# A change to a kernel

A Trainium2 kernel in raw Bass. Each change is traced through the code before it is run; then its result is given, and at the end why.

## The inputs

From the reference program:

~~~python
kernel_name = 'mk_decoder_preln_d2_seqx_r8_7d42bb'
~~~

The reference program's inputs, by name, type and shape:

~~~text
x: float32 [2, 512, 128]
ctx_1024: float32 [2, 77, 128]
L0_attn_Wq: float32 [128, 128]
L0_attn_bq: float32 [128]
L0_attn_Wk: float32 [128, 128]
L0_attn_bk: float32 [128]
L0_attn_Wv: float32 [128, 128]
L0_attn_bv: float32 [128]
L0_attn_Wo: float32 [128, 128]
L0_attn_bo: float32 [128]
L0_attn_sample_idx: int32 [256]
L0_xattn_Wq: float32 [128, 128]
L0_xattn_bq: float32 [128]
L0_xattn_Wk: float32 [128, 128]
L0_xattn_bk: float32 [128]
L0_xattn_Wv: float32 [128, 128]
L0_xattn_bv: float32 [128]
L0_xattn_Wo: float32 [128, 128]
L0_xattn_bo: float32 [128]
L0_ffn_router_weight: float32 [16, 128]
L0_ffn_e_bias: float32 [16]
L0_ffn_gate_w: float32 [16, 64, 128]
L0_ffn_up_w: float32 [16, 64, 128]
L0_ffn_down_w: float32 [16, 128, 64]
L0_ffn_sh_gate_w: float32 [128, 128]
L0_ffn_sh_up_w: float32 [128, 128]
L0_ffn_sh_down_w: float32 [128, 128]
L1_attn_w_r: float32 [128, 128]
L1_attn_w_k: float32 [128, 128]
L1_attn_w_v: float32 [128, 128]
L1_attn_w_g: float32 [128, 128]
L1_attn_w_o: float32 [128, 128]
L1_attn_time_maa_k: float32 [128]
L1_attn_time_maa_v: float32 [128]
L1_attn_time_maa_r: float32 [128]
L1_attn_time_maa_g: float32 [128]
L1_attn_time_decay: float32 [16]
L1_attn_time_faaaa: float32 [16]
L1_attn_ln_g: float32 [128]
L1_attn_ln_b: float32 [128]
L1_xattn_W_q: float32 [128, 128]
L1_xattn_b_q: float32 [128]
L1_xattn_W_k: float32 [128, 128]
L1_xattn_b_k: float32 [128]
L1_xattn_W_v: float32 [128, 128]
L1_xattn_b_v: float32 [128]
L1_xattn_W_o: float32 [128, 128]
L1_xattn_b_o: float32 [128]
L1_ffn_router_w: float32 [4, 128]
L1_ffn_rn_g: float32 [128]
L1_ffn_rn_b: float32 [128]
L1_ffn_w1: float32 [4, 128, 256]
L1_ffn_ln_g: float32 [4, 256]
L1_ffn_ln_b: float32 [4, 256]
L1_ffn_w2: float32 [4, 256, 128]
L1_ffn_on_g: float32 [128]
L1_ffn_on_b: float32 [128]
~~~

## The kernel

This version passes the check below. Parts that the changes do not touch are left out, as marked.

~~~python
from contextlib import ExitStack
import concourse.bass as bass
from concourse import mybir
ALU = mybir.AluOpType
ACT = mybir.ActivationFunctionType
AXX = mybir.AxisListType.X
F32 = mybir.dt.float32
BF16 = mybir.dt.bfloat16
F32R = mybir.dt.float32r
I32 = mybir.dt.int32
U32 = mybir.dt.uint32
P = 128
D = 128
B, S = 2, 512
T = B * S
NT = T // P
CB = S // P
# ... lines 18 to 21 left out
G = H // 4
# ... lines 23 to 30 left out
NM = 9
# ... lines 32 to 35 left out
COLS = ["a_bq", "a_bk", "x0_bq", "x0_bk", "x1_bq", "x1_bk", "maa_k", "maa_v", "maa_r", "maa_g",
        "td", "rn_g", "rn_b", "hn_g", "hn_b"]
COL = {n: i for i, n in enumerate(COLS)}
NCOL = len(COLS) + 16
# ... lines 40 to 44 left out
def build(nc, x, sidx, consts, small, selx, bdx, cols, rows, wa, wb, ctxt, wm, rw, wr, tdrow, urow, w1, w2, rwf, ebias, out):
    with ExitStack() as ctx:
        def sb(name, shape, dt=F32):
            return ctx.enter_context(nc.sbuf_tensor(name, shape, dt))
        made = {}
        def s(name):
            if name not in made:
                made[name] = ctx.enter_context(nc.semaphore(name))
            return made[name]
        ps = ctx.enter_context(nc.psum_tensor("ps", [P, 8, 512], F32))
# ... lines 55 to 66 left out
        colsb = sb("colsb", [P, NCOL])
# ... lines 68 to 70 left out
        wm_sb = sb("wm_sb", [P, 3 * NM * P])
# ... lines 72 to 81 left out
        def col(n):
            return colsb[:, COL[n]:COL[n] + 1]
        def row(n):
            return rowsb[:, ROW[n] * P:(ROW[n] + 1) * P]
        def w(n):
            for names, t in ((WA, wa_sb), (WB, wb_sb), (WR, wr_sb)):
                if n in names:
                    i = names.index(n)
                    return t[:, i * P:(i + 1) * P]
        x_tm = sb("x_tm", [P, NT, D])
        xn_tm = sb("xn_tm", [P, NT, D])
        xnT = sb("xnT", [P, B, S + 1])
        KT = sb("KT", [P, B, S])
        V_tm = sb("V_tm", [P, NT, D])
        attnT = sb("attnT", [P, B, S])
# ... lines 97 to 108 left out
        Qh_f, Qh = sb2("Qh", [P, B, S])
        Ql_f, Ql = sb2("Ql", [P, B, S])
        Qp_f, Qp = sb2("Qp", [P, G, T])
# ... lines 112 to 122 left out
        mneg = sb("mneg", [P, B, S], F32R)
# ... lines 124 to 133 left out
        def xnchunk(c):
            return xnT[:, c // CB, 1 + (c % CB) * P:1 + (c % CB + 1) * P]
# ... lines 136 to 172 left out
        QTx = Qh_f
        NPT = 12
        PTx = [aux[:, i * S:(i + 1) * S] for i in range(8)] + [big[:, 4096 + i * S:4096 + (i + 1) * S] for i in range(4)]
        rsx = big[:, 6144:6656]
        NAT_BANK = ((0, 2, 6, 0, 2, 6, 0, 2), (6, 4, 6, 4, 6, 4, 6, 4))
# ... lines 178 to 186 left out
        rank = sb("rank", [P, NT, E])
        den = sb("den", [P, NT])
        comb = bd_f[:, 2560:3584].rearrange("p (c q n) -> p c q n", c=NT, q=4)
        combT = aux[:, 3072:4096].rearrange("p (b n) -> p b n", b=B)
        pairsel = sb("pairsel", [P, 2 * P])
        hs = [Qp_f[:, i // 2, (i % 2) * S:(i % 2 + 1) * S] for i in range(8)] + [bd_f[:, 0:S]] + \
# ... lines 193 to 200 stand in the diff
        Rw = aux[:, 0:1024].rearrange("p (b n) -> p b n", b=B)
        Ktm = aux[:, 1024:2048].rearrange("p (c n) -> p c n", c=NT)
        GT = aux[:, 2048:3072].rearrange("p (b n) -> p b n", b=B)
        Vx = big[:, 0:4096].rearrange("p (i h n) -> p i h n", i=2, h=H)
        gv = sb("gv", [P, B, CB * H])
        gn = sb("gn", [P, B, CB * H])
# ... lines 207 to 213 left out
        hn = [t.rearrange("p (c n) -> p c n", n=FE * FH) for t in
              (big[:, 0:4096], Wtab[:, :, :].rearrange("p h n -> p (h n)"),
               Qp_f[:, :, :].rearrange("p g t -> p (g t)")[:, 0:2 * FE * FH])]
# ... lines 217 to 232 left out
        def _(sp):
# ... lines 234 to 240 left out
            sp.dma_start(colsb[:, :], cols).then_inc(s("in_attn"), 16)
# ... lines 242 to 251 left out
            sp.dma_start(wr_sb[:, :], wr).then_inc(s("in_last"), 16)
            sp.dma_start(rw_sb[:, E:E + FE], rwf).then_inc(s("in_last"), 16)
            sp.wait_ge(s("x_up"), NT)
            sp.dma_start(sel_sb, selx).then_inc(s("in_sel"), 16)
            for b in range(B):
                sp.wait_ge(s(f"dn_ps{b}"), NM)
# ... lines 258 to 263 left out
        def wait_x(eng, k, c):
            if k == 0:
                eng.wait_ge(s(f"x_in{c // CB}"), 16)
            else:
                eng.wait_ge(s("x_up"), NT * (k - 1) + c + 1)
        @block.tensor
        def _(pe):
            mm, tr = nc.tensor.matmul, nc.tensor.transpose
            def keep_warm(n, bank):
                for _ in range(n):
                    mm(ps[:, bank, :], const16[:, 0:P], const16[:, 0:512], start=True, stop=True)
            def turn_batch(k, b, bank):
                for j in range(CB):
                    pe.wait_ge(s("xn"), NT * k + CB * b + j + 1)
                    i = tr(ps[:, bank, j * P:(j + 1) * P], xn_tm[:, CB * b + j, :], ident)
                i.then_inc(s("xnT_ps"), 1)
            def ln_transpose(k, sem="xn", out_sem="xnT_ps", bank=6):
                for b in range(B):
                    for j in range(CB):
                        pe.wait_ge(s(sem), NT * k + CB * b + j + 1)
                        i = tr(ps[:, bank + b, j * P:(j + 1) * P], xn_tm[:, CB * b + j, :], ident)
                    i.then_inc(s(out_sem), 1)
            pe.wait_ge(s("filled"), 1)
            keep_warm(24, 0)
            pe.wait_ge(s("in_first"), 16 * 3)
            ln_transpose(0)
# ... lines 290 to 298 left out
            for b in range(B):
                pe.wait_ge(s("xnT"), b + 1)
                mm(ps[:, 4 + b, :], w("a_q"), xnT[:, b, 1:S + 1], start=True, stop=True).then_inc(s("a_q_ps"), 1)
            for b in range(B):
                mm(ps[:, b, :], w("a_k"), xnT[:, b, 1:S + 1], start=True, stop=True).then_inc(s("a_k_ps"), 1)
# ... lines 304 to 308 left out
            def pre_groups():
                for i, (l, kind) in enumerate(PRE_ORDER):
# ... lines 311 to 393 left out
            for b in range(B):
                for c in range(CB):
                    mm(ps[:, 2, b * P:(b + 1) * P], inv_s, V_tm[:, CB * b + c, :], start=(c == 0), stop=(c == CB - 1))
                for c in range(CB):
                    i = mm(ps[:, 2, 256 + b:257 + b], V_tm[:, CB * b + c, :], inv_s[:, 0:1], start=(c == 0),
# ... lines 399 to 411 left out
            for n in range(NG + 3):
# ... lines 413 to 427 left out
                if 0 <= m < NG:
# ... lines 429 to 431 left out
                    for c in range(CB):
                        i = mm(ps[:, 4 + m % 2, 0:32], PTa[:, m % 2, c * P:(c + 1) * P],
                               V_tm[:, CB * b + c, 32 * g:32 * g + 32], start=(c == 0), stop=(c == CB - 1))
# ... lines 435 to 448 left out
            def context(l, k):
                L = f"x{l}"
                keep_warm(8, 2)
                ln_transpose(k)
                keep_warm(3, 2)
                for b in range(B):
                    pe.wait_ge(s("xnT"), 2 * k + b + 1)
                    mm(ps[:, 4 + b, :], w(f"{L}_q"), xnT[:, b, 1:S + 1], start=True, stop=True).then_inc(s("x_q_ps"), 1)
# ... lines 457 to 459 left out
                def natural(b, r):
                    j, u = r // 2, r % 2
                    bank, done = NAT_BANK[b][r], 16 * l + 8 * b
# ... lines 463 to 473 left out
                    for v in range(2):
                        rows = slice(32 * (2 * u + v), 32 * (2 * u + v) + 32)
                        mm(ps[:, bank + v, 0:4 * NC], QTx[rows, b, j * P:(j + 1) * P], Kbd[rows, l, b, 0:4 * NC],
# ... lines 477 to 534 left out
                    if c < 2:
                        values(0, c + 1)
                values(1, 0)
                values(1, 1)
                output_half(0, 0)
                output_half(0, 1)
# ... lines 541 to 546 stand in the diff
                b, i = n // NM, n % NM
                g, u = GU_BANK[moe_pair(n)]
                pe.wait_ge(s("xnT"), 2 * 2 + b + 1 if n < 5 else 2 * 2 + 2)
                if n >= 6:
                    pe.wait_ge(s("m_h1"), n - 2)
                elif n in (2, 3, 4):
                    pe.wait_ge(s("m_h1"), n - 1)
                mm(ps[:, g, :], wm_sb[:, i * P:(i + 1) * P], xnT[:, b, 1:S + 1], start=True,
                   stop=True).then_inc(s("g_ps"), 1)
                mm(ps[:, u, :], wm_sb[:, (NM + i) * P:(NM + i + 1) * P], xnT[:, b, 1:S + 1], start=True,
# ... lines 557 to 567 left out
            def down(b, i):
                n = NM * b + i
                if i < NM - 1:
                    pe.wait_ge(s("m_h2"), b * (NM - 1) + i + 1)
                else:
                    pe.wait_ge(s("m_h1"), NM * B)
                for c in range(CB):
                    r = mm(ps[:, 6 + b, c * P:(c + 1) * P], hs[n][:, c * P:(c + 1) * P],
                           wm_sb[:, (2 * NM + i) * P:(2 * NM + i + 1) * P], start=(i == NM - 1 and c == 0),
                           stop=(i == NM - 2), skip_group_check=True)
                r.then_inc(s(f"dn_ps{b}"), 1)
            keep_warm(6, 2)
            output_half(1, 0)
            turn_batch(2, 0, 3)
# ... lines 582 to 587 left out
            turn_batch(2, 1, 7)
            gate_up(4)
            pe.wait_ge(s("xnT"), 2 * 2 + 2)
# ... lines 591 to 601 left out
            for n in range(13, B * NM):
# ... lines 603 to 606 left out
            down(0, NM - 1)
            for i in range(3):
                down(0, i)
            for m in range(4, 8):
                expand(m)
            for i in range(3, 7):
                down(0, i)
            for m in range(8, 12):
                expand(m)
            down(0, 7)
            down(1, NM - 1)
            for i in range(3):
# ... lines 619 to 664 stand in the diff
                pe.wait_ge(s("r_kt"), b + 1)
                for q in range(4):
                    rows = slice(32 * q, 32 * q + 32)
                    if c >= 1:
                        pe.wait_ge(s("r_p"), 4 * (c - 1) + q + 1)
                    mm(ps[:, q, :], KTr[rows, b, ts], Rbd[rows, b, :, ts], start=True, stop=True).then_inc(s("r_s_ps"), 1)
            def r_state(c):
                if c % CB < CB - 1:
                    pe.wait_ge(s("r_kv"), 2 * (c // CB) + 2)
                    pe.wait_ge(s("r_vt"), c // CB + 1)
                    if c >= 1:
                        pe.wait_ge(s("um"), c - c // CB)
                    mm(ps[:, 5, 0:P], Ktm[:, c, :], V_tm[:, c, :], start=True, stop=True).then_inc(s("u_st_ps"), 1)
# ... lines 678 to 704 left out
                           ident, start=True, stop=True)
                i.then_inc(s("r_sp_ps"), 1)
            def r_output(b):
                pe.wait_ge(s("r_yg"), b + 1)
                pe.wait_ge(s("r_g"), B)
                pe.wait_ge(s("um"), B * (CB - 1))
# ... lines 711 to 723 stand in the diff
                    r_out(c - 1)
                if c == 1:
                    r_project_rows(1)
                if c in (2, 3):
                    r_project_g(c - 2)
                if c < NT:
# ... lines 730 to 741 left out
            def f_hidden(c):
                pe.wait_ge(s("xnT"), 2 * 5 + c // CB + 1)
# ... lines 744 to 775 left out
            keep_warm(6, 2)
            output_half(1, 0)
            turn_batch(5, 0, 3)
# ... lines 779 to 783 left out
            turn_batch(5, 1, 5)
            f_hidden(3)
            pe.wait_ge(s("rwgb"), 2)
            pe.wait_ge(s("xnT"), 2 * 5 + 2)
# ... lines 788 to 802 left out
        def _(act):
            A = nc.scalar.activation
            def copy_batch(k, b, bank):
                act.wait_ge(s("xnT_ps"), 2 * k + b + 1)
                A(xnT[:, b, 1:S + 1], ps[:, bank, :], ACT.Copy).then_inc(s("xnT"), 1)
            def ln_copy(k):
                for b in range(B):
                    if k == 0 and b == 0:
                        act.wait_ge(s("filled"), 2)
                    act.wait_ge(s("xnT_ps"), 2 * k + b + 1)
                    A(xnT[:, b, 1:S + 1], ps[:, 6 + b, :], ACT.Copy).then_inc(s("xnT"), 1)
            ln_copy(0)
            for b in range(B):
                act.wait_ge(s("xsamp_ps"), b + 1)
                A(xsamp[:, b, :], ps[:, b, 0:NS], ACT.Copy).then_inc(s("xsamp"), 1)
            act.wait_ge(s("in_attn"), 16 * 3)
            for b in range(B):
                act.wait_ge(s("ks_ps"), b + 1)
                A(KsT[:, b, :], ps[:, 2 + b, 0:NS], ACT.Identity, bias=col("a_bk")).then_inc(s("ks"), 1)
            for b in range(B):
                act.wait_ge(s("ks"), b + 1)
                A(Ksh[:, b, :], KsT[:, b, :], ACT.Copy).then_inc(s("ksh"), 1)
            for b in range(B):
                act.wait_ge(s("a_q_ps"), b + 1)
                A(QT[:, b, :], ps[:, 4 + b, :], ACT.Identity, bias=col("a_bq")).then_inc(s("a_q"), 1)
                act.wait_ge(s("a_q"), b + 1)
                A(Qh[:, b, :], QT[:, b, :], ACT.Copy).then_inc(s("a_qh"), 1)
            act.wait_ge(s("in_first"), 16 * 3)
            def key_blocks(m):
                act.wait_ge(s("a_kp_ps"), m + 1)
                for v in range(2):
# ... lines 834 to 836 left out
                    for j in range(4):
                        i = A(bda[:, u % 4, j, :], ps[:, 7, v * NS:(v + 1) * NS], ACT.Copy, scale=quad[:, j:j + 1])
                    i.then_inc(s("a_bd"), 1)
            def query_rows(m):
                act.wait_ge(s("a_pk_ps"), m + 1)
                A(Qp[:, m % G, (m // G) * S:(m // G + 1) * S], ps[:, 6, :], ACT.Copy).then_inc(s("a_qp"), 1)
            key_blocks(0)
            query_rows(0)
            for b in range(B):
                act.wait_ge(s("a_k_ps"), b + 1)
                A(KT[:, b, :], ps[:, b, :], ACT.Identity, bias=col("a_bk")).then_inc(s("a_k"), 1)
            def pre_copies():
                for i, (l, kind) in enumerate(PRE_ORDER):
                    act.wait_ge(s("pre_ps"), i + 1)
                    if kind == "k":
                        act.wait_ge(s("bkm"), 2)
                        src = ps[:, 6, 0:B * NCP].rearrange("p (b n) -> p b n", b=B)[:, :, 0:NC]
                        for j in range(4):
                            r = A(Kbd[:, l, :, j * NC:(j + 1) * NC], src, ACT.Identity, scale=gm[:, j:j + 1], bias=bkm[:, l, j:j + 1])
                    else:
                        r = A(Vst[0:CW, l, kind, :, :], ps[0:CW, 6, 0:3 * P].rearrange("p (c n) -> p c n", c=3), ACT.Copy)
# ... lines 858 to 860 left out
            for n in range(B * G * CB):
# ... lines 862 to 868 left out
                elif n in QROWS_AT:
                    b = QROWS_AT.index(n)
                    act.wait_ge(s("a_qt_ps"), b + 1)
                    A(Qh[:, b, :], ps[:, 6, :], ACT.Copy).then_inc(s("a_qth"), 1)
                if n == 5:
                    act.wait_ge(s("in_ctx"), 16 * 9)
                    A(lamr[:, :], tdr[:, :], ACT.Exp).then_inc(s("lam"), 1)
                    A(lamc[:, 0:1], col("td"), ACT.Exp).then_inc(s("lam"), 1)
                if n == 13:
                    act.wait_ge(s("lam_ok"), 4)
                    A(rpow[:, :], trow, ACT.Exp, scale=lamc[:, 1:2]).then_inc(s("tabs"), 1)
                    A(kpow[:, :], lamr[:, :], ACT.Exp, scale=ncol).then_inc(s("tabs"), 1)
                    A(w128, lamc[:, 1:2], ACT.Exp, scale=float(P)).then_inc(s("tabs"), 1)
                if n == 21:
                    act.wait_ge(s("gap"), 1)
# ... lines 884 to 889 stand in the diff
            for n in range(B * G + 1):
                if n < B * G:
                    act.wait_ge(s("nb"), n + 1)
                    if n >= 2:
                        act.wait_ge(s("pta_ps"), n - 1)
                    A(Pa[:, n % 2, :], ps[:, n % 2, :], ACT.Exp, bias=nb[:, n:n + 1], scale=ASCALE,
                      accum_out=rsum[:, n:n + 1]).then_inc(s("a_exp"), 1)
                m = n - 1
                if m >= 0:
# ... lines 899 to 901 left out
                    A(PTa[:, m % 2, :], ps[:, 2 + m % 2, :], ACT.Copy).then_inc(s("pta"), 1)
            for b in range(B):
                act.wait_ge(s("ao_ps"), b + 1)
                A(attnT[:, b, :], ps[:, 6 + b, :], ACT.Identity, bias=Vmc[:, b:b + 1]).then_inc(s("a_at"), 1)
            def context(l, k):
                L = f"x{l}"
                ln_copy(k)
                for b in range(B):
                    act.wait_ge(s("x_q_ps"), 2 * l + b + 1)
                    A(QTx[:, b, :], ps[:, 4 + b, :], ACT.Identity, bias=col(f"{L}_bq")).then_inc(s("x_qt"), 1)
                def negative_max(b):
                    act.wait_ge(s("x_mt_ps"), 2 * l + b + 1)
                    A(mneg[:, b, :], ps[:, MAX_BANK[b], :], ACT.Copy, scale=-1.0).then_inc(s("x_mneg"), 1)
                if l == 0:
                    act.wait_ge(s("in_sel"), 16)
                    for q in range(4):
                        i = A(pairsel[32 * q:32 * q + E, :].rearrange("p (v n) -> p v n", v=2),
                              sel_sb[0:E, :].rearrange("p (v q n) -> p v q n", v=2, q=4)[:, :, q, :], ACT.Copy)
                    i.then_inc(s("selx"), 1)
                negative_max(0)
                for n in range(24):
# ... lines 923 to 926 left out
                    A(PTx[n % NPT][0:CW, :], ps[0:CW, n % 4, :], ACT.Exp, scale=ASCALE).then_inc(s("x_exp"), 1)
# ... lines 928 to 934 left out
            copy_batch(2, 0, 3)
            for n in range(4):
                silu(n)
            copy_batch(2, 1, 7)
            silu(4)
            act.wait_ge(s("rl_ps"), 1)
            A(sg[:, :, :].rearrange("p c e -> p (c e)"), ps[:, 4, 0:NT * E], ACT.Exp, scale=-1.0).then_inc(s("m_en"), 1)
            for n in range(5, 13):
                silu(n)
            for b in range(B):
                act.wait_ge(s("cT_ps"), b + 1)
# ... lines 946 to 952 stand in the diff
                for j in range(4):
                    i = A(Rbd[:, b, j, ts], ps[:, 4, ts], ACT.Copy, scale=gm[:, j:j + 1])
                i.then_inc(s("rbd"), 1)
            def r_keys(b):
                act.wait_ge(s("r_pj_ps"), 4 * b + 2)
# ... lines 958 to 964 stand in the diff
                A(GT[:, b, :], ps[:, 4, :], ACT.Silu).then_inc(s("r_g"), 1)
            def r_sum(b):
                act.wait_ge(s("y_ps"), 4 * CB * (b + 1))
                A(yc[:, b, :], ps[:, 6 + b, :], ACT.Copy).then_inc(s("r_y"), 1)
            def r_deviation(b):
                act.wait_ge(s("r_var"), b + 1)
                A(gn[:, b, :], gv[:, b, :], ACT.Sqrt).then_inc(s("r_sd"), 1)
            act.wait_ge(s("in_last"), 16 * 2)
            A(rwgb[:, 0:FE], rw_sb[:, E:E + FE], ACT.Copy, scale=col("rn_g")).then_inc(s("rwgb"), 1)
            A(rwgb[:, FE:2 * FE], rw_sb[:, E:E + FE], ACT.Copy, scale=col("rn_b")).then_inc(s("rwgb"), 1)
            act.wait_ge(s("gm"), 1)
            r_blocks(0, 0)
# ... lines 977 to 982 stand in the diff
            r_values(1)
            r_gates(0)
            r_gates(1)
            r_sum(0)
            r_deviation(0)
# ... lines 988 to 990 left out
            copy_batch(5, 0, 3)
            copy_batch(5, 1, 5)
            def f_norm(c):
                act.wait_ge(s("f_st"), c + 1)
                for e in range(FE - 1):
                    if e == 2:
                        act.wait_ge(s("f_hv"), c + 1)
                    A(hn[c][:, e * FH:(e + 1) * FH], ps[:, HB[c % 3] + e // 2, (e % 2) * FH:(e % 2 + 1) * FH],
                      ACT.Identity, scale=frs[:, c, e:e + 1], bias=fnm[:, c, e:e + 1]).then_inc(s("f_hn"), 1)
            def f_relu(b, q):
# ... lines 1001 to 1003 left out
                A(hidT[:, q, :], ps[:, 4 + (8 * b + q) % 2, :], ACT.Relu, scale=colsb[:, len(COLS) + q:len(COLS) + q + 1],
                  bias=colsb[:, len(COLS) + 8 + q:len(COLS) + 9 + q]).then_inc(s("f_hT"), 1)
# ... lines 1006 to 1018 left out
        def _(dve):
# ... lines 1020 to 1025 left out
            def ln_stats(k, b):
                cs = range(CB * b, CB * b + CB)
                for c in cs:
                    wait_x(dve, k, c)
                    i = V.bn_stats(st[:, c, :], x_tm[:, c, :])
                link(i)
                for c in cs:
                    i = V.bn_aggr(mv[:, c, :], st[:, c, :])
                link(i)
                V.tensor_scalar(veps[:, CB * b:CB * b + CB], mv[:, CB * b:CB * b + CB, 1], 1e-5, None,
                                ALU.add).then_inc(s("veps"), 1)
            def ln_norm(k, b):
                dve.wait_ge(s("rstd"), 2 * k + b + 1)
                for c in range(CB * b, CB * b + CB):
                    V.tensor_scalar(xn_tm[:, c, :], x_tm[:, c, :], mv[:, c, 0:1], rstd[:, c:c + 1],
                                    ALU.subtract, ALU.mult).then_inc(s("xn"), 1)
            def add_residual(bank, b, sem, ops):
                dve.wait_ge(s(ops), b + 1)
                cs = slice(CB * b, CB * b + CB)
                V.tensor_tensor(x_tm[:, cs, :], ps[:, bank, :].rearrange("p (c d) -> p c d", c=CB), x_tm[:, cs, :],
                                ALU.add).then_inc(s(sem), CB)
            ln_stats(0, 0)
            dve.wait_ge(s("in_first"), 16 * 3)
            V.tensor_reduce(gm[:, :], hmask.rearrange("p (g j) -> p j g", g=G), AXX, ALU.add).then_inc(s("gm"), 1)
            dve.wait_ge(s("gm"), 1)
            V.tensor_copy(indT[:, 0:4 * NC].rearrange("p (j n) -> p j n", j=4),
                          gm[:, :].unsqueeze(2).broadcast_to([P, 4, NC])).then_inc(s("gm"), 1)
# ... lines 1053 to 1056 left out
            ln_stats(0, 1)
            ln_norm(0, 0)
            ln_norm(0, 1)
            for b in range(B):
                dve.wait_ge(s("ksh"), b + 1)
                V.tensor_tensor(Ksl[:, b, :], KsT[:, b, :], Ksh[:, b, :].bitcast(F32), ALU.subtract).then_inc(s("ksl"), 1)
            for b in range(B):
                dve.wait_ge(s("a_qh"), b + 1)
                V.tensor_tensor(Ql[:, b, :], QT[:, b, :], Qh[:, b, :].bitcast(F32), ALU.subtract).then_inc(s("a_ql"), 1)
            dve.wait_ge(s("in_attn"), 16 * 3)
            for l in range(2):
                V.tensor_scalar(bkm[:, l, :], gm[:, :], col(f"x{l}_bk"), None, ALU.mult).then_inc(s("bkm"), 1)
            for b in range(B):
                dve.wait_ge(s("a_v_ps"), b + 1)
                V.tensor_tensor(V_tm[:, CB * b:CB * b + CB, :], ps[:, 2 + b, :].rearrange("p (c d) -> p c d", c=CB),
                                row("a_bv").unsqueeze(1).broadcast_to([P, CB, D]), ALU.add).then_inc(s("a_v"), 1)
# ... lines 1073 to 1075 left out
            for n in range(B * G * CB):
# ... lines 1077 to 1083 left out
                if n - 2 in QROWS_AT:
                    q = QROWS_AT.index(n - 2)
                    dve.wait_ge(s("a_qth"), q + 1)
                    V.tensor_tensor(Ql[:, q, :], ps[:, 6, :], Qh[:, q, :].bitcast(F32), ALU.subtract).then_inc(s("a_qtl"), 1)
            dve.wait_ge(s("mx"), 4 * NT)
            dve.wait_ge(s("mean_ps"), 1)
            V.tensor_tensor(Mx[:, :, :, :], Mx[:, :, :, :],
                            ps[:, 7, 0:NT * H].rearrange("p (b c h) -> p c b h", b=B, c=CB), ALU.subtract).then_inc(s("m"), 1)
# ... lines 1092 to 1102 left out
            for b in range(B):
                V.tensor_tensor(diag[b].rearrange("p (h n) -> p h n", h=H), idxf[:, :].unsqueeze(1).broadcast_to([32, H, SLOTS]),
                                ident[0:32, H * b:H * (b + 1)].unsqueeze(2).broadcast_to([32, H, SLOTS]),
# ... lines 1106 to 1117 left out
            for b in range(B):
# ... lines 1119 to 1121 left out
                V.scalar_tensor_tensor(out=Qbd[:, b, :, :], in0=ps[:, 2 + b, :].rearrange("p (h n) -> p h n", h=H),
                                       scalar=col("a_bq"), in1=hmask.unsqueeze(2).broadcast_to([P, H, SLOTS]),
                                       op0=ALU.add, op1=ALU.mult).then_inc(s("qbd"), 1)
            for n in range(B * G + 2):
# ... lines 1126 to 1132 left out
                if m >= 0:
# ... lines 1134 to 1138 left out
                    link(V.scalar_tensor_tensor(out=dgt[:, m, :], in0=ps[:, 4 + m % 2, 0:32], scalar=rinv[:, m:m + 1],
                                                in1=Vmb[:, b, 32 * g:32 * g + 32], op0=ALU.mult, op1=ALU.subtract))
                    V.tensor_tensor(dg[:, m, :], dgt[:, m, :], slotmask, ALU.mult).then_inc(s("dg"), 1)
            for b in range(B):
                dve.wait_ge(s("xb"), b + 1)
                add_residual(b, b, "x_up", "a_op_ps")
                ln_stats(1, b)
            ln_norm(1, 0)
            ln_norm(1, 1)
            def context(l, xbk, after):
                def take_max(b, r):
                    j, u = r // 2, r % 2
                    bank = NAT_BANK[b][r]
                    dve.wait_ge(s("x_s_ps"), 2 * (16 * l + 8 * b + r + 1))
                    V.tensor_reduce(mxp[:, b, j, 64 * u:64 * u + 64:HD].rearrange("p (v h) -> p v h", v=2),
                                    ps[:, bank:bank + 2, 0:4 * NC].rearrange("p v (h n) -> p v h n", n=NC),
                                    AXX, ALU.max).then_inc(s("x_mx"), 1)
                def normalise(b, halves):
                    dve.wait_ge(s("x_sum"), 24 * l + 12 * b + 12)
                    for h in halves:
                        half_of = slice(h * 256, h * 256 + 256)
                        src, r = ps[:, SUM_BANK[b], half_of], rsx[:, half_of]
                        if l == 0:
                            link(V.tensor_scalar(r, src, 1e-9, None, ALU.add))
# ... lines 1163 to 1167 left out
                def add_output(b):
# ... lines 1169 to 1171 left out
                    V.tensor_tensor(x_tm[:, cs, :], ps[:, OUT_BANK[b], :].rearrange("p (c d) -> p c d", c=CB), x_tm[:, cs, :],
                                    ALU.add).then_inc(s("x_up"), CB)
# ... lines 1174 to 1179 left out
                ln_stats(after, 0)
                normalise(1, (0,))
                ln_norm(after, 0)
                normalise(1, (1,))
                return add_output
            def product(n):
                u = GU_BANK[n % 2 if n < 5 else (2, 1, 0)[(n - 5) % 3]][1]
                dve.wait_ge(s("m_silu"), n + 1)
                dve.wait_ge(s("u_ps"), n + 1)
                V.tensor_tensor(hs[n], hs[n], ps[:, u, :], ALU.mult).then_inc(s("m_h1"), 1)
            add_output = context(0, 2, 2)
            product(0)
            add_output(1)
            ln_stats(2, 1)
            product(1)
            ln_norm(2, 1)
            product(2)
            product(3)
            product(4)
            dve.wait_ge(s("m_en"), 1)
            dve.wait_ge(s("in_moe"), 16 * 3)
            link(V.tensor_scalar(sg[:, :, :], sg[:, :, :], 1.0, None, ALU.add))
            link(V.reciprocal(sg[:, :, :], sg[:, :, :]))
            link(V.tensor_tensor(sc[:, :, :], sg[:, :, :], eb_sb[:, :].unsqueeze(1).broadcast_to([P, NT, E]), ALU.add))
            product(5)
# ... lines 1205 to 1215 left out
            V.tensor_tensor(r4(7), r4(4), r4(5), ALU.add).then_inc(s("pair_sum"), 1)
            product(6)
            dve.wait_ge(s("pair_sum"), 1)
            def rank_of(vals, cnt, dst, before, t1, t2):
                me = vals.unsqueeze(3).broadcast_to([P, NT, cnt, cnt])
                other = vals.unsqueeze(2).broadcast_to([P, NT, cnt, cnt])
                bm = before.unsqueeze(1).broadcast_to([P, NT, cnt, cnt])
# ... lines 1223 to 1225 left out
                link(V.tensor_tensor(t1, t1, t2, ALU.add))
# ... lines 1227 to 1230 left out
            product(7)
            link(V.tensor_scalar(r4(1), r4(0), 1.5, None, ALU.is_lt))
            link(V.memset(masked[:, :, E:E + 4], NEG))
            link(V.tensor_tensor(masked[:, :, 0:E].rearrange("p c (g e) -> p c g e", g=EG), s4,
                                 r4(1).unsqueeze(3).broadcast_to([P, NT, EG, 4]), ALU.mult))
# ... lines 1236 to 1238 left out
            product(8)
# ... lines 1240 to 1243 left out
            product(9)
            link(V.tensor_scalar(rank[:, :, :], struck[:, :, 0:E], STRUCK, None, ALU.is_equal))
            link(V.tensor_tensor(rank[:, :, :], rank[:, :, :], sg[:, :, :], ALU.mult))
            link(V.reduce_sum(den[:, :], rank[:, :, :], AXX))
            link(V.tensor_scalar(den[:, :], den[:, :], 1e-20, None, ALU.add))
            link(V.reciprocal(den[:, :], den[:, :]))
            link(V.tensor_scalar(den[:, :], den[:, :], 2.5, None, ALU.mult))
# ... lines 1251 to 1295 stand in the diff
                                       op0=ALU.mult, op1=ALU.add).then_inc(s("r_yc"), 1)
                dve.wait_ge(s("r_yc"), b + 1)
                V.tensor_tensor(sq[:, b, :], yc[:, b, :], yc[:, b, :], ALU.mult).then_inc(s("r_sq"), 1)
            def r_variance(b):
                dve.wait_ge(s("r_var_ps"), b + 1)
                V.tensor_scalar(gv[:, b, :], ps[:, 6 + b, 0:CB * H], 1.0 / HD, 64e-5, ALU.mult, ALU.add).then_inc(s("r_var"), 1)
            def r_scale(b):
# ... lines 1303 to 1308 left out
                V.scalar_tensor_tensor(out=gx[b].rearrange("p (g d) -> p g d", d=HD), in0=t.unsqueeze(2).broadcast_to(wide),
                                       scalar=1.5, in1=r.unsqueeze(2).broadcast_to(wide), op0=ALU.add,
                                       op1=ALU.mult).then_inc(s("r_rs"), 1)
            def r_gate(b):
# ... lines 1313 to 1315 left out
                link(V.tensor_scalar(y, y, col("hn_g"), col("hn_b"), ALU.mult, ALU.add))
                V.tensor_tensor(y, y, GT[:, b, :], ALU.mult).then_inc(s("r_yg"), 1)
            for m in range(NT):
# ... lines 1319 to 1325 left out
                if j < CB - 1:
# ... lines 1327 to 1336 left out
                    else:
                        dve.wait_ge(s("state"), k)
                        V.scalar_tensor_tensor(out=St[:, k % 2, :], in0=St[:, (k - 1) % 2, :], scalar=w128, in1=Um[:, :],
                                               op0=ALU.mult, op1=ALU.add).then_inc(s("state"), 1)
# ... lines 1341 to 1353 left out
            def add_recurrence(b):
                dve.wait_ge(s("r_op_ps"), b + 1)
                cs = slice(CB * b, CB * b + CB)
                V.tensor_tensor(x_tm[:, cs, :], ps[:, 4 + b, :].rearrange("p (c d) -> p c d", c=CB), x_tm[:, cs, :],
                                ALU.add).then_inc(s("x_up"), CB)
            add_recurrence(0)
            ln_stats(4, 0)
            r_gate(1)
            ln_norm(4, 0)
            add_recurrence(1)
            ln_stats(4, 1)
            ln_norm(4, 1)
            add_output = context(1, 4, 5)
            add_output(1)
            ln_stats(5, 1)
            def f_stats(c):
# ... lines 1370 to 1376 left out
                V.tensor_scalar(fve[:, c, :], fmv[:, c, :, 1], 1e-5, None, ALU.add).then_inc(s("f_ve"), 1)
            def f_shift(c):
# ... lines 1379 to 1382 left out
                V.tensor_scalar(hn[c][:, e * FH:(e + 1) * FH], ps[:, HB[c % 3] + 1, FH:2 * FH], fmv[:, c, e, 0:1],
                                frs[:, c, e:e + 1], ALU.subtract, ALU.mult).then_inc(s("f_hv"), 1)
            def f_combine(c):
                dve.wait_ge(s("f_o_ps"), c + 1)
                bank = ps[:, 6 + c % 2, :]
                link(V.tensor_scalar(otm[:, c, :], bank[:, 0:P], fw[:, c, 0:1], None, ALU.mult))
                for e in range(1, FE):
                    i = V.scalar_tensor_tensor(out=otm[:, c, :], in0=bank[:, e * P:(e + 1) * P], scalar=fw[:, c, e:e + 1],
                                               in1=otm[:, c, :], op0=ALU.mult, op1=ALU.add)
# ... lines 1392 to 1395 left out
            ln_norm(5, 1)
# ... lines 1397 to 1400 left out
            V.tensor_scalar(f2[:, :], f2[:, :], 1e-5, None, ALU.add).then_inc(s("f_v2"), 1)
# ... lines 1402 to 1407 left out
            link(V.tensor_tensor(lg[:, :, :], raw, f2[:, :].unsqueeze(2).broadcast_to([P, NT, FE]), ALU.mult))
            link(V.tensor_tensor(lg[:, :, :], lg[:, :, :], ps[:, 4, NT * FE:(NT + 1) * FE].unsqueeze(1).broadcast_to([P, NT, FE]),
                                 ALU.add))
            link(V.tensor_reduce(f1[:, :], lg[:, :, :], AXX, ALU.max))
            V.tensor_tensor(fsm[:, :, :], lg[:, :, :], f1[:, :].unsqueeze(2).broadcast_to([P, NT, FE]),
                            ALU.subtract).then_inc(s("fsub"), 1)
# ... lines 1414 to 1419 left out
            link(V.tensor_tensor(fsm[:, :, :], fsm[:, :, :], f1[:, :].unsqueeze(2).broadcast_to([P, NT, FE]), ALU.mult))
# ... lines 1421 to 1426 left out
            link(V.tensor_scalar(f1[:, :], f1[:, :], 1e-8, None, ALU.add))
            f_shift(5)
            link(V.reciprocal(f1[:, :], f1[:, :]))
            link(V.tensor_tensor(fw[:, :, :], fw[:, :, :], f1[:, :].unsqueeze(2).broadcast_to([P, NT, FE]), ALU.mult))
# ... lines 1431 to 1434 left out
            def last_layernorm(b):
# ... lines 1436 to 1444 left out
                V.tensor_scalar(veps[:, sl], mv[:, sl, 1], 1e-5, None, ALU.add).then_inc(s("veps"), 1)
                dve.wait_ge(s("rstd"), 2 * 6 + b + 1)
                for c in cs:
                    i = V.tensor_scalar(otm[:, c, :], otm[:, c, :], mv[:, c, 0:1], rstd[:, c:c + 1], ALU.subtract, ALU.mult)
                link(i)
                link(V.tensor_tensor(otm[:, sl, :], otm[:, sl, :], row("on_g").unsqueeze(1).broadcast_to([P, CB, D]), ALU.mult))
                dve.wait_ge(s("xb"), 6 + b + 1)
                V.tensor_tensor(otm[:, sl, :], otm[:, sl, :], x_tm[:, sl, :], ALU.add).then_inc(s("final"), 1)
# ... lines 1453 to 1457 left out
        def _(pool):
            Gp = nc.gpsimd
            def inv_std(k):
                for b in range(B):
                    pool.wait_ge(s("veps"), 2 * k + b + 1)
                    sl = slice(CB * b, CB * b + CB)
                    Gp.tensor_tensor(rstd[:, sl], veps[:, sl], half[:, 0:CB], ALU.pow).then_inc(s("rstd"), 1)
            def with_bias(k, name):
                for b in range(B):
                    pool.wait_ge(s("xn"), NT * k + CB * (b + 1))
                    sl = slice(CB * b, CB * b + CB)
                    Gp.tensor_tensor(x_tm[:, sl, :], x_tm[:, sl, :], row(name).unsqueeze(1).broadcast_to([P, CB, D]),
                                     ALU.add).then_inc(s("xb"), 1)
            def repeat_context():
                for b in range(B):
                    Gp.tensor_copy(ctx4[:, b, 0:4 * NC].rearrange("p (h n) -> p h n", h=4),
                                   ctxT[:, b, 0:NC].unsqueeze(1).broadcast_to([P, 4, NC]))
                Gp.memset(ctx4[:, :, 4 * NC:KP], 0.0).then_inc(s("ctxrep"), 1)
            def prepare_blocks():
                Gp.memset(mxp[:, :, :, :], 0.0)
                Gp.memset(indT[:, 4 * NC:KP].bitcast(F32), 0.0)
                Gp.memset(Kbd[:, :, :, 4 * NC:KP], 0.0).then_inc(s("x_init"), 1)
            def value_blocks(l):
                for b in range(B):
                    pool.wait_ge(s("pre"), 3 * l + 2 + b)
                    v = Vst[0:CW, l, b, :, :]
                    Gp.tensor_tensor(v, v, row(f"x{l}_bv")[0:CW].unsqueeze(1).broadcast_to([CW, 3, P]), ALU.add).then_inc(s("vb"), 1)
                    pool.wait_ge(s("vb"), 2 * l + b + 1)
                    v = v.rearrange("p c (g n) -> p c g n", g=G)
                    Gp.tensor_tensor(v, v, headsum[0:CW, :, :].unsqueeze(2).broadcast_to([CW, 3, G, 32]), ALU.mult).then_inc(s("vbdx"), 1)
            Gp.memset(half[:, :], -0.5).then_inc(s("filled"), 1)
            Gp.memset(xnT[:, :, 0:1], 0.0).then_inc(s("filled"), 1)
            Gp.memset(sel4[:, :, :].bitcast(F32), 0.0).then_inc(s("filled"), 1)
# ... lines 1491 to 1494 left out
            for t, where in terms.items():
                i = Gp.tensor_copy(sel4[:, t, :].rearrange("p (h t d) -> p h t d", t=4, d=HD)[:, :, where, :],
                                   ident.rearrange("p (h d) -> p h d", d=HD).unsqueeze(2).broadcast_to([P, H, 2, HD]))
            i = Gp.tensor_copy(ones_r[:, :], ones[0:32, :])
# ... lines 1499 to 1504 left out
            Gp.tensor_scalar(lamr[:, :], lamr[:, :], 3.0e38, None, ALU.min).then_inc(s("lam_ok"), 1)
            Gp.tensor_scalar(lamc[:, 0:1], lamc[:, 0:1], 3.0e38, None, ALU.min).then_inc(s("lam_ok"), 1)
            pool.wait_ge(s("lam_ok"), 2)
            Gp.tensor_scalar(lamc[:, 1:2], lamc[:, 0:1], -1.0, None, ALU.mult).then_inc(s("lam_ok"), 2)
            Gp.tensor_tensor(Wtab[:, :, :], gapT.unsqueeze(1).broadcast_to([P, H, P]),
                             lamr[:, ::HD].unsqueeze(2).broadcast_to([P, H, P]), ALU.mult).then_inc(s("gap"), 1)
# ... lines 1511 to 1513 left out
            Gp.memset(Vx[:, :, :, :], 0.0).then_inc(s("filled"), 1)
            pool.wait_ge(s("wexp"), 1)
            Gp.tensor_tensor(Wtab[:, :, :], Wtab[:, :, :], causal.unsqueeze(1).broadcast_to([P, H, P]),
                             ALU.mult).then_inc(s("wmask"), 1)
            inv_std(1)
            pool.wait_ge(s("x_mx"), 2)
            with_bias(1, "x0_bo")
            Gp.memset(comb[:, :, :, E:32], 0.0).then_inc(s("filled"), 1)
# ... lines 1522 to 1533 stand in the diff
                    pool.wait_ge(s("y_ps"), 4 * (c - 1))
# ... lines 1535 to 1542 stand in the diff
            inv_std(5)
            for c in range(NT):
                if c == 1:
                    pool.wait_ge(s("f_v2"), 1)
                    Gp.tensor_tensor(f2[:, :], f2[:, :], half[:, 0:NT], ALU.pow).then_inc(s("f_r2"), 1)
                pool.wait_ge(s("f_ve"), c + 1)
                Gp.tensor_tensor(frs[:, c, :], fve[:, c, :], half[:, 0:FE], ALU.pow).then_inc(s("f_rs"), 1)
            with_bias(5, "on_b")
            inv_std(6)
def kernel(**inputs):
# ... lines 1553 to 1559 left out
    def every(v):
        return np.broadcast_to(v, (P,) + v.shape)
# ... lines 1562 to 1566 left out
    consts = side([np.eye(P, dtype=f), np.ones((P, P), f), np.full((P, P), 1.0 / S, f), gap, causal, same_head,
                   every(np.arange(S, dtype=f))])
# ... lines 1569 to 1594 left out
    wr = side([a[R1 + n].T for n in ("w_r", "w_k", "w_v", "w_g", "w_o")])
# ... lines 1596 to 1612 left out
    args.append(nc.dram_tensor("out_dram", (B, S, D), F32, kind="ExternalOutput").ap())
    build(nc, *args)
    return run_bass_kernel_spmd(nc, [arrays], core_ids=[0]).results[0]["out_dram"]
~~~

## The check

Each version is built for the chip and then run in the instruction-level simulator with its race detector on. The run must end, and the outputs must be finite and agree with the reference within bounds. A version can fail by a data race, a semaphore race, a deadlock, NaN or inf, wrong values, a read of memory that it has not written, or a refusal by the build. The simulator fills memory that was never written with NaN and refuses most reads of bytes that still belong to an earlier tile.

## Change 1, to the kernel above

~~~diff
--- before.py
+++ after.py
@@ -193,8 +193,8 @@
              [big[:, 4096 + i * S:4096 + (i + 1) * S] for i in range(8)] + [bd_f[:, 2048:2048 + S]]
         GU_BANK = ((0, 2), (1, 3), (6, 7))
         W_BANK = (1, 3, 0, 2)
-        xx = Qh_f[:, :, :]
-        mixes = Qp_f[:, :, :].rearrange("p m (b n) -> p m b n", b=B)
+        wmix = sb("wmix", [P, 4, 2, P])
+        mixc = sb("mixc", [P, 4])
         Rbd = bd_f[:, :].rearrange("p (b j t) -> p b j t", b=B, j=4)
         KTr = Ql_f
         Pr = big[:, 4096:8192].rearrange("p (i h t) -> p i h t", i=2, h=H)
@@ -541,6 +541,45 @@
                 values(1, 2)
                 return output_half
             output_half = context(0, 1)
+            def now(b, j=None):
+                return xnT[:, b, 1:S + 1] if j is None else xnT[:, b, 1 + j * P:1 + (j + 1) * P]
+            def before(b, j=None):
+                return xnT[:, b, 0:S] if j is None else xnT[:, b, j * P:(j + 1) * P]
+            def mixed(bank, b, i):
+                mm(ps[:, bank, :], wmix[:, i, 0, :], now(b), start=True, stop=False)
+                return mm(ps[:, bank, :], wmix[:, i, 1, :], before(b), start=False, stop=True)
+            def mixed_rows(bank, b, i):
+                for j in range(CB):
+                    o = ps[:, bank, j * P:(j + 1) * P]
+                    mm(o, now(b, j), wmix[:, i, 0, :], start=True, stop=False)
+                    r = mm(o, before(b, j), wmix[:, i, 1, :], start=False, stop=True)
+                return r
+            def r_project_r(b):
+                pe.wait_ge(s("xnT"), 2 * 3 + b + 1)
+                if b:
+                    pe.wait_ge(s("rbd"), 2)
+                    pe.wait_ge(s("r_kv"), 1)
+                mixed(4, b, 0).then_inc(s("r_pj_ps"), 1)
+            def r_project_k(b):
+                if b:
+                    pe.wait_ge(s("r_kv"), 2)
+                mixed((5, 7)[b], b, 1).then_inc(s("r_pj_ps"), 1)
+            def r_project_rows(b):
+                if b:
+                    pe.wait_ge(s("rbd"), 4)
+                    pe.wait_ge(s("r_kv"), 3)
+                mixed_rows((6, 4)[b], b, 1).then_inc(s("r_pj_ps"), 1)
+                if b:
+                    pe.wait_ge(s("r_kt"), 2)
+                else:
+                    pe.wait_ge(s("x_up"), 4 * NT)
+                mixed_rows(7, b, 2).then_inc(s("r_pj_ps"), 1)
+            def r_project_g(b):
+                if b:
+                    pe.wait_ge(s("r_g"), 1)
+                else:
+                    pe.wait_ge(s("r_kv"), 4)
+                mixed(4, b, 3).then_inc(s("r_gp_ps"), 1)
             def moe_pair(n):
                 return n % 2 if n < 5 else (2, 1, 0)[(n - 5) % 3]
             def gate_up(n):
@@ -619,46 +658,16 @@
                 down(1, i)
             for m in range(12, 16):
                 expand(m)
-            for i in range(3, 8):
-                down(1, i)
-            keep_warm(8, 4)
-            pe.wait_ge(s("x_up"), 3 * NT)
-            ln_transpose(3)
-            keep_warm(3, 4)
-            pe.wait_ge(s("in_last"), 16 * 2)
-            def r_project_r(b):
-                pe.wait_ge(s("mix"), 4 * b + 2)
-                if b:
-                    pe.wait_ge(s("rbd"), 2)
-                    pe.wait_ge(s("r_kv"), 1)
-                mm(ps[:, 4, :], w("w_r"), mixes[:, 2, b, :], start=True, stop=True).then_inc(s("r_pj_ps"), 1)
-            def r_project_k(b):
-                pe.wait_ge(s("mix"), 4 * b + 3)
-                if b:
-                    pe.wait_ge(s("r_kv"), 2)
-                mm(ps[:, (5, 7)[b], :], w("w_k"), mixes[:, 0, b, :], start=True, stop=True).then_inc(s("r_pj_ps"), 1)
-            def r_project_rows(b):
-                if b:
-                    pe.wait_ge(s("rbd"), 4)
-                    pe.wait_ge(s("r_kv"), 3)
-                else:
-                    pe.wait_ge(s("xnT"), 8)
-                for j in range(CB):
-                    i = mm(ps[:, (7, 4)[b], j * P:(j + 1) * P], mixes[:, 0, b, j * P:(j + 1) * P], w("w_k"), start=True, stop=True)
-                i.then_inc(s("r_pj_ps"), 1)
-                pe.wait_ge(s("mix"), 4 * b + 4)
-                if b:
-                    pe.wait_ge(s("r_kt"), 2)
-                for j in range(CB):
-                    i = mm(ps[:, (6, 7)[b], j * P:(j + 1) * P], mixes[:, 1, b, j * P:(j + 1) * P], w("w_v"), start=True, stop=True)
-                i.then_inc(s("r_pj_ps"), 1)
-            def r_project_g(b):
-                pe.wait_ge(s("mix_g"), b + 1)
-                if b:
-                    pe.wait_ge(s("r_g"), 1)
-                else:
-                    pe.wait_ge(s("r_kv"), 4)
-                mm(ps[:, 4, :], w("w_g"), mixes[:, 3, b, :], start=True, stop=True).then_inc(s("r_gp_ps"), 1)
+            turn_batch(3, 0, 6)
+            down(1, 3)
+            down(1, 4)
+            pe.wait_ge(s("wmix"), 8)
+            r_project_r(0)
+            down(1, 5)
+            r_project_k(0)
+            down(1, 6)
+            down(1, 7)
+            r_project_rows(0)
             def r_scores(c):
                 b, ts = c // CB, slice((c % CB) * P, (c % CB + 1) * P)
                 pe.wait_ge(s("rbd"), 2 * b + (c % CB) // 2 + 1)
@@ -711,13 +720,12 @@
                 for c in range(CB * b, CB * b + CB):
                     i = mm(ps[:, 4 + b, (c % CB) * P:(c % CB + 1) * P], xchunk(c, yc), w("w_o"), start=True, stop=True)
                 i.then_inc(s("r_op_ps"), 1)
-            r_project_r(0)
-            r_project_k(0)
-            r_project_rows(0)
             for c in range(NT + 1):
                 if c < NT:
                     r_scores(c)
                 if c == 0:
+                    pe.wait_ge(s("r_vt"), 1)
+                    turn_batch(3, 1, 7)
                     r_project_r(1)
                     r_project_k(1)
                 if c >= 1:
@@ -884,6 +892,13 @@
                     A(Wtab[:, :, :], Wtab[:, :, :], ACT.Exp, scale=-1.0).then_inc(s("wexp"), 1)
             act.wait_ge(s("mT_ps"), 1)
             A(MT[:, 0, :], ps[0:32, 6, :], ACT.Copy).then_inc(s("mT"), 1)
+            act.wait_ge(s("in_last"), 16 * 2)
+            A(mixc[:, :], colsb[:, COL["maa_k"]:COL["maa_k"] + 4], ACT.Copy, scale=-1.0, bias=1.0).then_inc(s("mixc"), 1)
+            act.wait_ge(s("mixc"), 1)
+            for i, (wn, mn) in enumerate((("w_r", "maa_r"), ("w_k", "maa_k"), ("w_v", "maa_v"), ("w_g", "maa_g"))):
+                o = COL[mn] - COL["maa_k"]
+                A(wmix[:, i, 0, :], w(wn), ACT.Copy, scale=mixc[:, o:o + 1]).then_inc(s("wmix"), 1)
+                A(wmix[:, i, 1, :], w(wn), ACT.Copy, scale=col(mn)).then_inc(s("wmix"), 1)
             act.wait_ge(s("vm_ps"), B)
             A(Vmb[:, :, :].rearrange("p b d -> p (b d)"), ps[:, 2, 0:2 * P], ACT.Copy).then_inc(s("vm"), 1)
             A(Vmc[:, :], ps[:, 2, 256:256 + B], ACT.Copy).then_inc(s("vm"), 1)
@@ -946,7 +961,7 @@
                 A(combT[:, b, :], ps[:, 5 - b, :], ACT.Copy).then_inc(s("combT"), 1)
             for n in range(13, B * NM):
                 silu(n)
-            ln_copy(3)
+            copy_batch(3, 0, 6)
             def r_blocks(b, h):
                 ts = slice(h * 256, (h + 1) * 256)
                 act.wait_ge(s("r_pj_ps"), 4 * b + 1)
@@ -958,7 +973,7 @@
                 A(KTr[:, b, :], ps[:, (5, 7)[b], :], ACT.Copy).then_inc(s("r_kt"), 1)
             def r_values(b):
                 act.wait_ge(s("r_pj_ps"), 4 * b + 4)
-                A(V_tm[:, CB * b:CB * b + CB, :], ps[:, (6, 7)[b], :].rearrange("p (c d) -> p c d", c=CB),
+                A(V_tm[:, CB * b:CB * b + CB, :], ps[:, 7, :].rearrange("p (c d) -> p c d", c=CB),
                   ACT.Copy).then_inc(s("r_vt"), 1)
             def r_gates(b):
                 act.wait_ge(s("r_gp_ps"), b + 1)
@@ -977,6 +992,7 @@
             r_keys(0)
             r_blocks(0, 1)
             r_values(0)
+            copy_batch(3, 1, 7)
             r_blocks(1, 0)
             r_keys(1)
             r_blocks(1, 1)
@@ -1251,45 +1267,48 @@
             dve.wait_ge(s("filled"), 5)
             V.tensor_tensor(comb[:, :, :, 0:E], rank[:, :, :].unsqueeze(2).broadcast_to([P, NT, 4, E]),
                             den[:, :].unsqueeze(2).unsqueeze(3).broadcast_to([P, NT, 4, E]), ALU.mult).then_inc(s("comb"), 1)
-            for n in range(10, B * NM):
-                product(n)
             dve.wait_ge(s("wmask"), 1)
             dve.wait_ge(s("in_ctx"), 16 * 9)
             def add_bonus(h):
                 V.scalar_tensor_tensor(out=Wtab[:, h, :], in0=ident, scalar=ur[:, h:h + 1], in1=Wtab[:, h, :],
                                        op0=ALU.mult, op1=ALU.add)
-            for m in range(B * (NM - 1)):
+            def weigh(m):
                 n = m // (NM - 1) * NM + m % (NM - 1)
                 dve.wait_ge(s("m_h1"), n + 1)
                 dve.wait_ge(s("w_ps"), m + 1)
                 V.tensor_tensor(hs[n], hs[n], ps[:, W_BANK[m % 4], :], ALU.mult).then_inc(s("m_h2"), 1)
-                add_bonus(m)
-            for b in range(B):
+            def add_moe(b):
                 dve.wait_ge(s(f"dn_ps{b}"), NM)
                 cs = slice(CB * b, CB * b + CB)
                 V.tensor_tensor(x_tm[:, cs, :], ps[:, 6 + b, :].rearrange("p (c d) -> p c d", c=CB), x_tm[:, cs, :],
                                 ALU.add).then_inc(s("x_up"), CB)
-                ln_stats(3, b)
+            for n in range(10, B * NM):
+                product(n)
+                add_bonus(2 * (n - 10))
+                add_bonus(2 * (n - 10) + 1)
+            for m in range(10):
+                weigh(m)
+            add_moe(0)
+            ln_stats(3, 0)
+            weigh(10)
+            weigh(11)
             ln_norm(3, 0)
-            ln_norm(3, 1)
-            for b in range(B):
-                dve.wait_ge(s("xnT"), 2 * 3 + b + 1)
-                V.tensor_tensor(xx[:, b, :], xnT[:, b, 0:S], xnT[:, b, 1:S + 1], ALU.subtract).then_inc(s("mix"), 1)
-                dve.wait_ge(s("mix"), 4 * b + 1)
-                for i, n in ((2, "maa_r"), (0, "maa_k"), (1, "maa_v")):
-                    V.scalar_tensor_tensor(out=mixes[:, i, b, :], in0=xx[:, b, :], scalar=col(n), in1=xnT[:, b, 1:S + 1],
-                                           op0=ALU.mult, op1=ALU.add).then_inc(s("mix"), 1)
+            for m in range(12, 16):
+                weigh(m)
+            add_moe(1)
+            ln_stats(3, 1)
             def r_decay_queries(b):
                 dve.wait_ge(s("rbd"), 2 * b + 2)
                 V.tensor_tensor(Rw[:, b, :].rearrange("p (c t) -> p c t", c=CB), ps[:, 4, :].rearrange("p (c t) -> p c t", c=CB),
                                 rpow[:, :].unsqueeze(1).broadcast_to([P, CB, P]), ALU.mult).then_inc(s("r_kv"), 1)
             def r_decay_keys(b):
                 dve.wait_ge(s("r_pj_ps"), 4 * b + 3)
-                V.tensor_tensor(Ktm[:, CB * b:CB * b + CB, :], ps[:, (7, 4)[b], :].rearrange("p (c d) -> p c d", c=CB),
+                V.tensor_tensor(Ktm[:, CB * b:CB * b + CB, :], ps[:, (6, 4)[b], :].rearrange("p (c d) -> p c d", c=CB),
                                 kpow[:, :].unsqueeze(1).broadcast_to([P, CB, D]), ALU.mult).then_inc(s("r_kv"), 1)
             dve.wait_ge(s("tabs"), 3)
             r_decay_queries(0)
             r_decay_keys(0)
+            ln_norm(3, 1)
             def r_centre(b):
                 dve.wait_ge(s("r_mean_ps"), b + 1)
                 V.scalar_tensor_tensor(out=yc[:, b, :], in0=ps[:, 6 + b, :], scalar=-1.0 / HD, in1=yc[:, b, :],
@@ -1522,12 +1541,6 @@
             inv_std(2)
             inv_std(3)
             pool.wait_ge(s("filled"), 5)
-            def mix_gate(b):
-                pool.wait_ge(s("mix"), 4 * (b + 1))
-                pool.wait_ge(s("r_kv"), 2)
-                Gp.tensor_tensor(mixes[:, 3, b, :], xx[:, b, :], col("maa_g").broadcast_to([P, S]), ALU.mult).then_inc(s("mix_gx"), 1)
-                pool.wait_ge(s("mix_gx"), b + 1)
-                Gp.tensor_tensor(mixes[:, 3, b, :], mixes[:, 3, b, :], xnT[:, b, 1:S + 1], ALU.add).then_inc(s("mix_g"), 1)
             for c in range(NT):
                 pool.wait_ge(s("r_vt"), c // CB + 1)
                 if c >= 2:
@@ -1535,8 +1548,6 @@
                 o = 2048 * (c % 2)
                 Gp.tensor_copy(big[:, o:o + H * (P + HD)].rearrange("p (h n) -> p h n", h=H)[:, :, 0:HD],
                                V_tm[:, c, :].rearrange("p (h d) -> p h d", h=H)).then_inc(s("vx"), 1)
-                if c in (1, 2):
-                    mix_gate(c - 1)
             inv_std(4)
             pool.wait_ge(s("x_mx"), 16 + 2)
             with_bias(4, "x1_bo")
~~~

### Trace

1. The diff, hunk by hunk.
 - Buffers: `xx` and `mixes` (views of `Qh_f`, `Qp_f`) go; `wmix` [P,4,2,P] F32 and `mixc` [P,4] come.
 - PE helpers: `now`, `before`, `mixed`, `mixed_rows` and `r_project_r/k/rows/g` are defined earlier. Banks are r in 4, k in 5/7, k rows in 6/4, v rows in 7, g in 4. New waits are on `xnT`, `x_up`, `rbd`, `r_kv`.
 - PE MoE tail: `ln_transpose(3)`, the `x_up` 3*NT wait and `in_last` go. `turn_batch(3, 0, 6)`, a `wmix` wait and projections of half 0 are interleaved with `down(1, 3..7)`.
 - PE recurrence loop: at c == 0, `r_vt` >= 1, then `turn_batch(3, 1, 7)`.
 - ACT: the `mixc` and `wmix` build; `ln_copy(3)` becomes `copy_batch(3, 0, 6)` and later `copy_batch(3, 1, 7)`; `r_values` reads bank 7.
 - DVE: `weigh`, `add_moe`, reordered `add_bonus`; the mixes go; `r_decay_keys` reads bank (6, 4)[b]; `ln_norm(3, 1)` moves after it.
 - Pool: `mix_gate` goes.

2. Buffers. `wmix` takes 4*2*128*4 = 4096 bytes per partition and `mixc` 16. The other allocations are partly left out, so no total can be formed.

3. Is the algebra right? The old mix was `(prev - x)*mu + x`, then W. The new form is W scaled per input row by 1-mu for `now` and by mu for `before`. `COL` puts maa_k, maa_v, maa_r, maa_g at 6..9, so the slice of four columns and `o` = 2, 0, 1, 3 select the right entries. Input rows lie on the partitions of `w(n)`, because `wr` is built from `.T`; the per-partition scale is the intended one. Column 0 of `xnT` is the Pool memset zero, so `before` is in bounds.

4. Accumulation. `mixed` opens with start=True and closes with stop=True in one bank. `mixed_rows` completes each 128-column group before the next one starts. The Trainium skill's PSUM page says a first matmul clears written bits, not data, over the bank; finished columns keep their values.

5. Who writes `wmix` before it is read? ACT waits `in_last` >= 32. SP issues both of those DMAs before `sp.wait_ge(s("x_up"), NT)`, so that wait depends on nothing late. `colsb` is covered by ACT's earlier `in_attn` wait. `mixc` is followed by `act.wait_ge(s("mixc"), 1)`. Eight increments follow and PE waits `wmix` >= 8 before `r_project_r(0)`.

6. DVE and PE in the MoE tail. The first trips `weigh(0)`.. need `w_ps` 1.., given by `expand`. `add_moe(0)` needs `dn_ps0` = 9, which `down(0, 7)` completes; that needs `m_h2` >= 8, and DVE has run `weigh(0..9)`. `x_up` goes from 16 to 20. `ln_stats(3, 0)` for c = 0..3 wants 17..20, which is met. `weigh(10)` and `weigh(11)` need `expand(11)` at most, issued before `down(0, 7)`. `expand`'s own waits are left out. `ln_norm(3, 0)` then lifts `xn` to 28, and `turn_batch(3, 0, 6)` wants 25..28.

7. Bank 6: does the transpose overwrite an unread sum? `xn` 25 comes after `add_moe(0)`, whose `x_up` `ln_stats(3, 0)` waited on, so the read of bank 6 has ended. `copy_batch(3, 0, 6)` waits `xnT_ps` >= 7 and takes `xnT` to 7; `r_project_r(0)` waits 2*3+0+1 = 7. This also covers the later k-row write to bank 6.

8. Next on PE: `down(1, 5)`, `r_project_k(0)` into bank 5, `down(1, 6)`, `down(1, 7)`. These need `m_h2` up to 1*8+7+1 = 16, given by `weigh(15)`, which waits only `m_h1` and `w_ps` 16 from `expand(15)`, earlier on PE. `dn_ps1` reaches 9, so `add_moe(1)` runs and `x_up` becomes 24.

9. `r_project_rows(0)`. With b = 0, `mixed_rows(6, 0, 1)` brings `r_pj_ps` to 3. Then the else branch: `pe.wait_ge(s("x_up"), 4 * NT)`, with NT = 8, so 32. Bank 7 holds the half-1 MoE sum that `add_moe(1)` reads, so some wait on `x_up` belongs here. Is 32 reachable at this place?
 Count the increments: attention `add_residual` twice CB = 4 gives 8; the first context's `add_output` for two halves gives 16; MoE gives 20 and 24; `add_recurrence` gives 28 and 32; the second context gives 40.
 The count agrees with `wait_x`, which wants NT*(k-1)+c+1: for k = 3 up to 24 with c = 7, for k = 4 from 25 to 32. The removed PE wait, after the MoE, was 3 * NT = 24 too.

10. Could the last 8 come without PE passing? `add_recurrence(b)` waits `r_op_ps` >= b+1. That is incremented in `r_output`, after the `w_o` matmuls on PE, later in the same stream. TensorE matmuls start in program order and the wait sits in its stream, so nothing after it is issued. The other engines run as far as they can: ACT does `r_blocks(0, 0)`, `r_keys(0)`, `r_blocks(0, 1)`, then stops in `r_values(0)` at `r_pj_ps` >= 4, with the value at 3. DVE does `r_decay_queries(0)` (rbd 2), `r_decay_keys(0)` (r_pj_ps 3) and `ln_norm(3, 1)`, before the recurrence, whose `add_recurrence` needs PE. Pool stops at `r_vt` >= 1. No printed increment of `x_up` remains outside the cycle.

11. Remaining places, briefly. `copy_batch(3, 1, 7)` follows `r_values(0)` on ACT, and PE's `r_vt` wait precedes `turn_batch(3, 1, 7)`, so bank 7 is handed over. The half-1 `r_project_r(1)` waits `xnT` 8. With `mix_gate` gone, no printed reader of `mix_g` remains. Writes into `bd_f` and `big` come after PE's `down` reads in order. Nothing there fails earlier.

12. Weighing. The `x_up` wait of 32 is met with the count at 24, on every schedule, and the two add_recurrence increments lie behind that same wait. The forecast is a deadlock between PE and the rest, found when PE reaches the v rows of half 0. An SBUF shortage from 4 KiB more is possible but unsupported by printed lines.

Verdict before the run: it deadlocks (chance of passing: 3 in 100).

### Result

The version deadlocked.

~~~text
DeadlockException: Deadlock detected!
simulate(): machine quiescent with 62 timeline(s) still parked — deadlock:
  core 0 I-1100: parked on SemWait { wait: SyncWait { sync_type: semaphore, id: 107, ant_name: Some("x_up"), wait_mode: sem_ge_imm, wait_value: Some(32), wait_reg: None }, receive_overhead_ns: 29 }
  core 0 I-2276: parked on SemWait { wait: SyncWait { sync_type: semaphore, id: 191, ant_name: Some("r_pj_ps"), wait_mode: sem_ge_imm, wait_value: Some(4), wait_reg: None }, receive_overhead_ns: 8 }
[cut]
~~~

## Trying a fix

Step 9 found this fault: the message's `x_up` wait for 32 is `4 * NT` in `r_project_rows(0)`, and the `r_pj_ps` wait for 4 is ACT's `r_values(0)`. Bank 7 needs only `add_moe(1)` finished, count 24, so `3 * NT` is the bound. The message is cut.

~~~diff
--- before.py
+++ after.py
@@ -573,5 +573,5 @@
                     pe.wait_ge(s("r_kt"), 2)
                 else:
-                    pe.wait_ge(s("x_up"), 4 * NT)
+                    pe.wait_ge(s("x_up"), 3 * NT)
                 mixed_rows(7, b, 2).then_inc(s("r_pj_ps"), 1)
             def r_project_g(b):
~~~

All downs of half 1 precede the wait, so `add_moe(1)` can raise `x_up` to 24 without PE passing it. The wait still orders its read of bank 7 before the v rows, and the last `weigh` reads of banks 0 to 3 before `r_scores(0)`. What remains is a second fault behind the deadlock, in the later bank hand-overs or in left-out waits; the printed ones (`r_vt`, `xnT` 8, `r_kv` 2) hold, so a pass is likely. Chance of passing: 90 in 100.

The patched version passed the check.

The run confirms that 24 can be reached at that place, and the check found no second fault behind the deadlock; the patched version was not run on a chip. The patch cures the fault and gives up none of the change. The wait still hands bank 7 over from `add_moe(1)`. The code shows no other place to mend, and the change's other hunks passed only together, so none is proven alone.

## Why change 1 failed

The rule comes from the code: an increment that is issued behind a wait on the same stream, or that depends on one issued there, cannot meet that wait. Here DVE's `add_recurrence` increments depend on PE's `r_op_ps`. Before the change, `pe.wait_ge(s("x_up"), 3 * NT)` stood ahead of `ln_transpose(3)` and held all the projections until the MoE sums had been read. A chip would hang too; the Trainium skill's page on debugging hangs lists unsatisfiable semaphore waits as a cause.

The trace in hindsight. The forecast was right. Step 9 decided it by its count of `x_up`, and step 10 closed the cycle through `r_op_ps`; both hold when recounted.

Step 1 is false in "New waits are on `xnT`, `x_up`, `rbd`, `r_kv`": the `rbd` waits of 2 and 4 and the `r_kv` waits of 1 to 4 stood in the removed PE helpers.

Step 6 rested in part on `expand`, whose waits are left out. Steps 2 and 12 left space open: the failing version reached the simulator, and the patched version passed with the same allocations, which settles it. No definite second fault was named, and the run showed none.

To carry over. When a change adds or moves a wait on a cumulative semaphore, or alters its count, count the increments that can occur before it passes. Check that none of those needed lies behind that wait on the same stream or depends, through another engine, on something that does.
